# A change to a kernel

A Trainium2 kernel in Tile for eight cores. Each change is traced through the code before it is run; then its result is given, and at the end why.

## The inputs

From the reference program:

~~~python
kernel_name = 'mk_hybrid_d1_jaxref_r8_ff60ff'
~~~

The reference program's inputs, by name, type and shape, before any split over the cores:

~~~text
L0_attn_a_x: bfloat16 [8, 256, 256]
L0_attn_a_q_a_w: bfloat16 [192, 256]
L0_attn_a_q_b_w: bfloat16 [2048, 192]
L0_attn_a_kv_a_w: bfloat16 [128, 256]
L0_attn_a_kv_b_w: bfloat16 [3072, 64]
L0_attn_a_o_w: bfloat16 [256, 2048]
L0_attn_b_wq: bfloat16 [256, 16, 128]
L0_attn_b_wk: bfloat16 [256, 16, 128]
L0_attn_b_wv: bfloat16 [256, 16, 128]
L0_attn_b_wo: bfloat16 [16, 128, 256]
L0_ffn_Wg: bfloat16 [8, 256, 256]
L0_ffn_Wu: bfloat16 [8, 256, 256]
L0_ffn_Wd: bfloat16 [8, 256, 256]
L0_ffn_Wr: bfloat16 [256, 8]
L0_ffn_temperature: bfloat16 [1]
~~~

## The kernel

This version passes the check below.

~~~python
from collections import deque
import numpy as np
import ml_dtypes
from concourse import mybir
import concourse.bass as bass
F = mybir.dt.float32
B = mybir.dt.bfloat16
A = mybir.ActivationFunctionType
O = mybir.AluOpType
E = mybir.EngineType
BF = ml_dtypes.bfloat16
CENTER = 1.0 / np.e
LOWER = 0.5 - np.log(4.0 / 3.0)
def input_shard_spec():
    return {"L0_attn_a_x": (("core_a", "core_b", "hbm"), None, None)}
def _consts():
    ident = np.eye(128, dtype=np.float32)
    perm = np.zeros((128, 384), np.float32)
    for j in range(64):
        perm[j, j] = perm[j, 64 + j] = 1.0
        perm[64 + j, 128 + j] = perm[64 + j, 192 + j] = 1.0
    for i in range(32):
        for base in (256, 320):
            perm[64 + 2 * i + 1, base + 2 * i] = -1.0
            perm[64 + 2 * i, base + 2 * i + 1] = 1.0
    t = np.arange(256, dtype=np.float32)[None, :]
    tha = (1.0 / 10000.0 ** (np.arange(0, 64, 2, dtype=np.float32) / 64)).astype(np.float32)
    anga = tha[(np.arange(128) % 64) // 2][:, None] * t
    thb = np.power(np.float32(10000.0), -np.arange(64, dtype=np.float32) / 64)
    angb = thb[np.arange(128) % 64][:, None] * t
    c0 = np.concatenate([ident, perm], 1).astype(BF)
    c1 = np.concatenate([np.cos(anga), np.sin(anga), np.cos(angb), np.sin(angb), -np.sin(angb)], 1).astype(BF)
    return c0, c1
def kernel(tc, ins, outs):
    nc = tc.nc
    V, S, G, T = nc.vector, nc.scalar, nc.gpsimd, nc.tensor
    out = outs[0]
    c0, c1 = _consts()
    c0d = nc.inline_tensor(c0, name="const_perm")
    c1d = nc.inline_tensor(c1, name="const_rope")
    with tc.sbuf_pool(name="wts", bufs=1) as wp, tc.sbuf_pool(name="acts", bufs=1) as ap_, \
            tc.sbuf_pool(name="work", bufs=4) as wk, tc.sbuf_pool(name="work6", bufs=6) as wk6, tc.sbuf_pool(name="work8", bufs=8) as w8, tc.sbuf_pool(name="work2", bufs=2) as w2p, tc.sbuf_pool(name="small", bufs=4) as sm, tc.psum_pool(name="ps", bufs=8) as pp:
        def ps(shape, dt=F):
            return pp.tile(shape, dt, tag="ps", name="ps")
        def bc(ap, n):
            return ap.unsqueeze(1).to_broadcast([128, n, ap.shape[-1]])
        x0 = ap_.tile([128, 2, 256], B, name="x0")
        nc.sync.dma_start(out=x0[:], in_=ins["L0_attn_a_x"][0].rearrange("(t p) e -> p t e", p=128))
        C0 = wp.tile([128, 512], B, name="C0")
        nc.scalar.dma_start(out=C0[:], in_=c0d[:, :])
        kva = wp.tile([128, 256], B, name="kva")
        nc.sync.dma_start(out=kva[:], in_=ins["L0_attn_a_kv_a_w"][:, :])
        qa = wp.tile([96, 2, 256], B, name="qa")
        nc.scalar.dma_start(out=qa[:], in_=ins["L0_attn_a_q_a_w"].rearrange("(t p) e -> p t e", p=96))
        kvb = ins["L0_attn_a_kv_b_w"].rearrange("(h j) c -> j h c", j=192)
        bd = wp.tile([128, 16, 128], B, name="bd")
        nc.scalar.dma_start(out=bd[0:64, :, 0:64], in_=kvb[0:64])
        qb = [wp.tile([128, 4, 192], B, name=f"qb{g}") for g in range(4)]
        qbv = ins["L0_attn_a_q_b_w"].rearrange("(h p) r -> p h r", p=128)
        C1 = wp.tile([128, 5, 256], B, name="C1")
        c1v = c1d[:, :].rearrange("p (a t) -> p a t", a=5)
        for g in range(4):
            nc.sync.dma_start(out=qb[g][:], in_=qbv[:, g * 4:(g + 1) * 4, :])
            if g == 0:
                nc.sync.dma_start(out=C1[:, 0:2, :], in_=c1v[:, 0:2, :])
        ow = [ap_.tile([128, 2048], B, name=f"ow{c}", tag=f"big{c}") for c in range(2)]
        for c in range(2):
            nc.sync.dma_start(out=ow[c][:], in_=ins["L0_attn_a_o_w"].rearrange("(c p) f -> c p f", p=128)[c])
        kvbv = wp.tile([128, 16, 64], B, name="kvbv")
        nc.sync.dma_start(out=kvbv[:], in_=kvb[64:192])
        wr = wp.tile([128, 2, 8], B, name="wr")
        nc.sync.dma_start(out=wr[:], in_=ins["L0_ffn_Wr"].rearrange("(c p) e -> p c e", p=128))
        tmp_t = wp.tile([128, 1], B, name="tmp_t")
        nc.sync.dma_start(out=tmp_t[:], in_=ins["L0_ffn_temperature"][None, :].to_broadcast([128, 1]))
        wg = wp.tile([128, 2, 8, 256], B, name="wg")
        wu = wp.tile([128, 2, 8, 256], B, name="wu")
        wd = wp.tile([128, 2, 8, 256], B, name="wd")
        for e0 in (0, 4):
            for wt, nm in ((wg, "L0_ffn_Wg"), (wu, "L0_ffn_Wu"), (wd, "L0_ffn_Wd")):
                for c in range(2):
                    nc.sync.dma_start(out=wt[:, c, e0:e0 + 4, :],
                                      in_=ins[nm][e0:e0 + 4].rearrange("e (c p) f -> c p e f", p=128)[c])
        nc.sync.dma_start(out=C1[:, 2:5, :], in_=c1v[:, 2:5, :])
        wq = wp.tile([128, 2, 2, 16, 64], B, name="wq")
        wk_ = wp.tile([128, 2, 2, 16, 64], B, name="wk")
        wv = wp.tile([128, 2, 2048], B, name="wv")
        wo = wp.tile([128, 16, 256], B, name="wo")
        for wt, nm in ((wq, "L0_attn_b_wq"), (wk_, "L0_attn_b_wk")):
            src = ins[nm].rearrange("(c p) h (eo d) -> c p eo h d", p=128, eo=2)
            for c in range(2):
                for eo in range(2):
                    nc.sync.dma_start(out=wt[:, c, eo], in_=src[c][:, eo])
        nc.sync.dma_start(out=wv[:], in_=ins["L0_attn_b_wv"].rearrange("(c p) h d -> p c (h d)", p=128))
        nc.sync.dma_start(out=wo[:], in_=ins["L0_attn_b_wo"].rearrange("h p m -> p h m"))
        ident = C0[:, 0:128]
        perm = C0[:, 128:512]
        cosa, sina, cosb = C1[:, 0, :], C1[:, 1, :], C1[:, 2, :]
        sinpm = C1[:, 3:5, :]
        def manual():
            m = tc.manual_schedule(engines={E.PE, E.Activation, E.DVE, E.Pool})
            m.__enter__()
            return m
        msched = [manual()]
        wrm = wp.tile([128, 512], B, name="wrm")
        V.memset(wrm[:], 0.0)
        mhalf = wp.tile([128, 1], F, name="mhalf")
        G.memset(mhalf[:], -0.5)
        G.memset(bd[0:64, :, 64:128], 0.0)
        G.memset(bd[64:128, :, 0:64], 0.0)
        m8c = [wp.tile([128, 8], F, name=f"m8c{i}") for i in range(2)]
        for m in m8c:
            V.memset(m[:], -2.0)
        cbias = wp.tile([128, 1], F, name="cbias")
        V.memset(cbias[:], 0.5 - CENTER)
        dmy = wp.tile([128, 1], F, name="dmy")
        V.memset(dmy[:], 0.0)
        cv = ap_.tile([128, 2, 65], B, name="cv")
        G.memset(cv[:, :, 64:65], 1.0)
        vs = [ap_.tile([128, 16, 129], B, name=f"vs{t}") for t in range(2)]
        for t in range(2):
            G.memset(vs[t][:, :, 128:129], 1.0)
        wr32 = wp.tile([128, 2, 8], F, name="wr32")
        id32 = wp.tile([128, 128], F, name="id32")
        hrtmp = wp.tile([128, 1], F, name="hrtmp")
        def preload(func):
            S.activation(sm.tile([128, 1], F, name="dmo", tag="dmo")[:], dmy[:], func)
        pw_ = ps([128, 512])
        def warm(n):
            for _ in range(n):
                T.matmul(pw_[:], lhsT=wrm[:, 0:128], rhs=wrm[:], start=True, stop=True)
        bg = deque()
        log = []
        def emit(f):
            log.append(f)
            f()
        def tick(n=1):
            for _ in range(n):
                if bg:
                    emit(bg.popleft())
        def flush():
            while bg:
                tick()
        def ln_ops(xt, xn):
            st = sm.tile([128, 6], F, name="st", tag="st")
            mv = sm.tile([128, 2], F, name="mv", tag="mv")
            rs = sm.tile([128, 1], F, name="rs", tag="rs")
            return [
                lambda: V.bn_stats(st[:], xt),
                lambda: V.bn_aggr(mv[:], st[:]),
                lambda: (V.tensor_scalar(rs[:], mv[:, 1:2], 1e-5, None, op0=O.add),
                         G.tensor_tensor(rs[:], rs[:], mhalf[:], op=O.pow)),
                lambda: V.tensor_scalar(xn[:], xt, mv[:, 0:1], rs[:], op0=O.subtract, op1=O.mult),
            ]
        def lnT(xn, xnT, x32=None):
            pt = ps([128, 2, 128], xn.dtype)
            for c in range(2):
                T.transpose(pt[:, c, :], xn[:, c * 128:(c + 1) * 128], ident if x32 is None else id32[:])
            S.copy(xnT, pt[:])
            if x32 is not None:
                V.tensor_copy(x32, pt[:])
        def route_ops(x32, t, wb):
            def tl(nm, n=8):
                return sm.tile([128, n], F, name=nm, tag="r_" + nm)
            th, nd, m1, w0, mx, mr, fb, se = [tl(n) for n in ("th", "nd", "m1", "w0", "mx", "mr", "fb", "se")]
            tt = tl("tt", 16)
            ws, ne, S1 = [tl(n, 1) for n in ("ws", "ne", "S1")]
            w = sm.tile([128, 8], B, name="w", tag="r_w")
            def spread(e0):
                pw = ps([128, 4, 128])
                for j in range(4):
                    T.matmul(pw[:, j, :], lhsT=w[:, e0 + j:e0 + j + 1].to_broadcast([128, 128]), rhs=ident, start=True, stop=True)
                S.copy(wb[:, e0:e0 + 4, :], pw[:])
            def first():
                z = ps([128, 8])
                for c in range(2):
                    T.matmul(z[:], lhsT=x32[:, c, :], rhs=wr32[:, c, :], start=c == 0, stop=c == 1)
                S.activation(th[:], z[:], A.Tanh, scale=hrtmp[:])
            return [
                first,
                lambda: (S.activation(nd[:], th[:], A.Abs, scale=0.5, bias=cbias[:]),
                         V.tensor_scalar(m1[:], th[:], 2.0 * LOWER - 1.0, None, op0=O.is_ge)),
                lambda: (S.activation(tt[:, 0:8], nd[:], A.Tanh, scale=5.0),
                         S.activation(tt[:, 8:16], nd[:], A.Tanh, scale=0.5 / 0.3),
                         V.scalar_tensor_tensor(m1[:], th[:], 0.0, m1[:], op0=O.is_le, op1=O.mult)),
                lambda: V.tensor_scalar(tt[:], tt[:], 1.0, 0.5, op0=O.add, op1=O.mult),
                lambda: V.reciprocal(tt[:], tt[:]),
                lambda: (V.max(mx[:], tt[:, 8:16]),
                         V.scalar_tensor_tensor(w0[:], tt[:, 0:8], 1.0, m1[:], op0=O.subtract, op1=O.mult, accum_out=ws[:])),
                lambda: V.tensor_copy(m8c[t][:, 0:2], mx[:, 0:2]),
                lambda: (V.match_replace(out=mr[:], in_to_replace=m8c[t][:], in_values=tt[:, 8:16], imm_value=1.0),
                         V.tensor_scalar(ne[:], ws[:], 1e-8, None, op0=O.is_lt)),
                lambda: V.tensor_tensor(fb[:], tt[:, 8:16], mr[:], op=O.subtract),
                lambda: V.scalar_tensor_tensor(se[:], fb[:], ne[:], w0[:], op0=O.mult, op1=O.add, accum_out=S1[:]),
                lambda: V.tensor_scalar(S1[:], S1[:], 1e-8, None, op0=O.max),
                lambda: V.reciprocal(S1[:], S1[:]),
                lambda: V.tensor_scalar(w[:], se[:], S1[:], None, op0=O.mult),
                lambda: spread(0),
                lambda: spread(4),
            ]
        def gu(xnT, e, hU, between=lambda: None):
            pg = ps([128, 2, 2, 128])
            for i, wt in enumerate((wg, wu)):
                for f in range(2):
                    for c in range(2):
                        T.matmul(pg[:, i, f, :], lhsT=wt[:, c, e, f * 128:(f + 1) * 128], rhs=xnT[:, c, :], start=c == 0, stop=c == 1)
            between()
            sg = wk6.tile([128, 2, 128], B, name="sg", tag="s1")
            S.activation(sg[:], pg[:, 0], A.Silu)
            between()
            V.tensor_tensor(hU[:], pg[:, 1], sg[:], op=O.mult)
        def weigh(en, hT, hU, wb, e):
            en.tensor_tensor(hT[:], hU[:], bc(wb[:, e, :], 2), op=O.mult)
        def down(po, hT, e):
            for f in range(2):
                T.matmul(po[:], lhsT=hT[:, f, :], rhs=wd[:, f, e, :], start=e == 0 and f == 0, stop=e == 7 and f == 1)
        def ffn_plain(xs, xo):
            for t in range(2):
                xn = w2p.tile([128, 256], F, name="xnp", tag="accP0")
                xnT = wk.tile([128, 2, 128], B, name="xnTp", tag="t1")
                x32 = w2p.tile([128, 2, 128], F, name="x32p", tag="accP1")
                wb = wk.tile([128, 8, 128], B, name="wbp", tag="wbp", bufs=1)
                for op in ln_ops(xs[t][:], xn):
                    op()
                lnT(xn, xnT[:], x32[:])
                for op in route_ops(x32, t, wb):
                    op()
                po = ps([128, 256])
                for e in range(8):
                    hT = wk.tile([128, 2, 128], B, name="hTp", tag="t2")
                    gu(xnT, e, hT)
                    weigh(V, hT, hT, wb, e)
                    down(po, hT, e)
                V.tensor_tensor(xo[t][:], po[:], xs[t][:], op=O.add)
        def ffn(xs, xo, first, mid, guard=None, GN=4):
            N = 16
            xn = [w2p.tile([128, 256], F, name="xn32", tag="xn32") for _ in range(2)]
            xnT = [w2p.tile([128, 2, 128], B, name="xnT", tag="xnTf") for _ in range(2)]
            x32 = [w2p.tile([128, 2, 128], F, name="x32", tag="x32") for _ in range(2)]
            wb = [w2p.tile([128, 8, 128], B, name="wb", tag="wb") for _ in range(2)]
            hU, hT, po = {}, {}, {}
            first(xn[0])
            lnT(xn[0], xnT[0][:], x32[0][:])
            log.clear()
            l1, r0, r1 = ln_ops(xs[1][:], xn[1]), route_ops(x32[0], 0, wb[0]), route_ops(x32[1], 1, wb[1])
            bg.extend([l1[0], r0[0], l1[1], l1[2], r0[1], r0[2], l1[3]] + r0[3:])
            todo_w, todo_d = deque(), deque()
            n = 0
            while n < N or todo_w or todo_d:
                if n == 4:
                    emit(lambda: lnT(xn[1], xnT[1][:], x32[1][:]))
                if n == 5:
                    bg.extend(r1)
                mid(n)
                if guard is not None and n == GN:
                    def redo(done=list(log)):
                        for op in ln_ops(xs[0][:], xn[0]):
                            op()
                        lnT(xn[0], xnT[0][:], x32[0][:])
                        for f in done:
                            f()
                    guard(redo)
                nd = len(todo_d)
                for _ in range(min(2, len(todo_w)) if n >= 5 else 0):
                    m = todo_w.popleft()
                    hT[m] = wk.tile([128, 2, 128], B, name="hT", tag="s3")
                    weigh(G if m % 2 == 0 and m < 14 else V, hT[m], hU.pop(m), wb[m // 8], m % 8)
                    todo_d.append(m)
                if n < N:
                    hU[n] = w8.tile([128, 2, 128], B, name="hU", tag="s2")
                    todo_w.append(n)
                    emit(lambda h=hU[n], t=n // 8, e=n % 8: gu(xnT[t], e, h, lambda: tick(2)))
                    if n == N - 1:
                        preload(A.Exp)
                for _ in range(min(2, nd)):
                    m = todo_d.popleft()
                    t, e = divmod(m, 8)
                    if e == 0:
                        po[t] = ps([128, 256])
                    down(po[t], hT.pop(m), e)
                    if e == 7:
                        V.tensor_tensor(xo[t][:], po[t][:], xs[t][:], op=O.add)
                tick(2)
                n += 1
            flush()
        warm(6)
        xnA = [w2p.tile([128, 256], B, name="xnb", tag="xnb") for t in range(2)]
        la, lb = [ln_ops(x0[:, t, :], xnA[t]) for t in range(2)]
        la[0](); lb[0](); la[1](); lb[1](); la[2](); lb[2]()
        V.tensor_copy(bd[64:128, :, 64:128], ident[64:128, 64:128].unsqueeze(1).to_broadcast([64, 16, 64]))
        la[3](); lb[3]()
        qaT = wp.tile([128, 2, 256], B, name="qaT")
        kw = wp.tile([128, 2, 384], B, name="kw")
        for c in range(2):
            pk = ps([128, 384])
            T.matmul(pk[:], lhsT=kva[:, c * 128:(c + 1) * 128], rhs=perm, start=True, stop=True)
            S.copy(kw[:, c, :], pk[:])
        pt = ps([128, 2, 192], B)
        for c in range(2):
            for t in range(2):
                T.transpose(pt[:, c, t * 96:(t + 1) * 96], qa[:, t, c * 128:(c + 1) * 128], ident[0:96, 0:96])
        S.copy(qaT[:, :, 0:192], pt[:])
        S.copy(qaT[:, :, 192:256], pt[:, :, 128:192])
        warm(2)
        xnTa = ap_.tile([128, 2, 256], B, name="xnTa")
        for t in range(2):
            lnT(xnA[t], xnTa[:, :, t * 128:(t + 1) * 128])
        w2a = [wp.tile([128, 2, 4, 64], B, name=f"w2a{g}") for g in range(4)]
        w2b = [wp.tile([128, 4, 64], B, name=f"w2b{g}") for g in range(4)]
        def w2prep(g):
            pa = ps([128, 4, 2, 64])
            for j in range(4):
                T.matmul(pa[:, j], lhsT=qb[g][:, j, 0:128], rhs=bd[:, 4 * g + j, :], start=True, stop=True)
            pb = ps([128, 4, 64])
            for j in range(4):
                for k in range(2):
                    T.matmul(pb[64 * k:64 * k + 64, j], lhsT=qb[g][:, j, 128:192], rhs=bd[:, 4 * g + j, 64 * k:64 * k + 64], start=True, stop=True)
            S.copy(w2a[g][:].rearrange("p k h d -> p h k d"), pa[:])
            V.tensor_copy(w2b[g][:], pb[:])
        pq = ps([128, 2, 256])
        for m in range(2):
            for c in range(2):
                T.matmul(pq[:, m, :], lhsT=qaT[:, c, m * 128:(m + 1) * 128], rhs=xnTa[:, c, :], start=c == 0, stop=c == 1)
        xq = ap_.tile([128, 2, 256], B, name="xq")
        S.copy(xq[:], pq[:])
        w2prep(0)
        pkk = ps([128, 2, 256])
        pkc = ps([128, 512])
        for m in range(2):
            for c in range(2):
                T.matmul(pkk[:, m, :], lhsT=kw[:, c, (m + 1) * 128:(m + 2) * 128], rhs=xnTa[:, c, :], start=c == 0, stop=c == 1)
        for c in range(2):
            T.matmul(pkc[:, 0:256], lhsT=kw[:, c, 0:128], rhs=xnTa[:, c, :], start=c == 0, stop=c == 1)
        for t in range(2):
            for c in range(2):
                T.matmul(pkc[:, 256 + t * 64:256 + (t + 1) * 64], lhsT=xnTa[:, c, t * 128:(t + 1) * 128], rhs=kw[:, c, 0:64], start=c == 0, stop=c == 1)
        kc = ap_.tile([128, 256], B, name="kc")
        k1 = ap_.tile([128, 256], B, name="k1")
        k2 = ap_.tile([128, 256], B, name="k2")
        kt_ = ap_.tile([128, 4, 256], B, name="kt")
        V.tensor_tensor(kt_[:, 0:2, :], pkk[:], bc(cosa, 2), op=O.mult)
        V.tensor_tensor(kt_[:, 2:4, :], pkk[:], bc(sina, 2), op=O.mult)
        S.copy(kc[:], pkc[:, 0:256])
        S.copy(cv[:, :, 0:64], pkc[:, 256:384].rearrange("p (t c) -> p t c", t=2))
        V.tensor_tensor(k1[:], kt_[:, 0, :], kt_[:, 3, :], op=O.add)
        V.tensor_tensor(k2[:], kt_[:, 2, :], kt_[:, 1, :], op=O.subtract)
        owT = [ap_.tile([128, 8, 256], B, name=f"owT{i}", tag=f"big{2 + i}") for i in range(2)]
        wvo = wp.tile([128, 8, 256], B, name="wvo")
        def prep_owT(g):
            po = ps([128, 4, 256], B)
            for j in range(4):
                h = g * 4 + j
                for c in range(2):
                    T.transpose(po[:, j, c * 128:(c + 1) * 128], ow[c][:, h * 128:(h + 1) * 128], ident)
            S.copy(owT[g // 2][:, (g % 2) * 4:(g % 2) * 4 + 2, :], po[:, 0:2])
            V.tensor_copy(owT[g // 2][:, (g % 2) * 4 + 2:(g % 2) * 4 + 4, :], po[:, 2:4])
        def prep_wvo(g):
            pw = ps([128, 2, 256])
            for j in range(2):
                h = 4 * g + 2 * j
                T.matmul(pw[0:64, j, :], lhsT=kvbv[:, h, :], rhs=owT[h // 8][:, h % 8, :], start=True, stop=True)
                T.matmul(pw[64:128, j, :], lhsT=kvbv[:, h + 1, :], rhs=owT[h // 8][:, h % 8 + 1, :], start=True, stop=True)
            (S.copy if g % 2 else V.tensor_copy)(wvo[:, 2 * g:2 * g + 2, :], pw[:])
        pta, on, oTa, ptb, onb, oTb = [], [], [], [], [], []
        def alloc_a():
            pta[:] = [ap_.tile([128, 2, 256], B, name=f"pta{h}", tag=f"pt{h}") for h in range(16)]
            on[:] = [ap_.tile([128, 16, 64], B, name=f"ona{t}", tag=f"on{t}") for t in range(2)]
            oTa[:] = [ap_.tile([128, 8, 128], B, name=f"oTa{t}", tag=f"oT{t}") for t in range(2)]
        def alloc_b():
            ptb[:] = [ap_.tile([128, 384], B, name=f"ptb{h}", tag=f"pt{h}") for h in range(16)]
            onb[:] = [ap_.tile([128, 16, 128], B, name=f"onb{t}", tag=f"on{t}") for t in range(2)]
            oTb[:] = [ap_.tile([128, 16, 128], B, name=f"oTb{t}", tag=f"oT{t}") for t in range(2)]
        alloc_a()
        recA = ap_.tile([128, 2, 16], F, name="recA")
        qs = {}
        def a_q(g):
            pc, pr = ps([128, 2, 256]), ps([128, 2, 256])
            for j in range(2):
                T.matmul(pc[:, j], lhsT=w2a[g][:, 0, 2 * j:2 * j + 2, :], rhs=xq[:, 0, :], start=j == 0, stop=False)
                T.matmul(pr[:, j], lhsT=w2a[g][:, 1, 2 * j:2 * j + 2, :], rhs=xq[:, 0, :], start=j == 0, stop=False)
            for j in range(2):
                T.matmul(pc[:, j], lhsT=w2b[g][0:64, 2 * j:2 * j + 2, :], rhs=xq[0:64, 1, :], start=False, stop=j == 1)
                T.matmul(pr[:, j], lhsT=w2b[g][64:128, 2 * j:2 * j + 2, :], rhs=xq[64:128, 1, :], start=False, stop=j == 1)
            qc = wk.tile([128, 2, 256], B, name="qc", tag="t1")
            q1 = wk.tile([128, 2, 256], B, name="q1", tag="t2")
            q2 = wk.tile([128, 2, 256], B, name="q2", tag="t3")
            S.copy(qc[:], pc[:])
            V.tensor_tensor(q1[:], pr[:], bc(cosa, 2), op=O.mult)
            V.tensor_tensor(q2[:], pr[:], bc(sina, 2), op=O.mult)
            qs[g] = (qc, q1, q2)
        def a_s(p):
            sc = [ps([128, 2, 256]), ps([128, 2, 256])]
            for k in range(2):
                for n, (kk, qq) in enumerate(zip((kc, k1, k2), qs[p // 2])):
                    for h in range(2):
                        r = slice(64 * h, 64 * h + 64)
                        T.matmul(sc[h][:, k, :], lhsT=kk[r, k * 128:(k + 1) * 128], rhs=qq[r, p % 2, :], start=n == 0, stop=n == 2)
            for h in range(2):
                S.activation(pta[2 * p + h][:], sc[h][:], A.Exp)
        def a_av(t, h0, nh):
            po = ps([128, nh, 65])
            for j in range(nh):
                for k in range(2):
                    T.matmul(po[:, j, :], lhsT=pta[h0 + j][:, k, t * 128:(t + 1) * 128], rhs=cv[:, k, :], start=k == 0, stop=k == 1)
            rc = recA[:, t, h0:h0 + nh]
            V.reciprocal(rc, po[:, :, 64])
            V.tensor_tensor(on[t][:, h0:h0 + nh, :], po[:, :, 0:64], rc.unsqueeze(2).to_broadcast([128, nh, 64]), op=O.mult)
        def a_T(t, p0, np_):
            pt = ps([128, np_, 128], B)
            for j in range(np_):
                p = p0 + j
                T.transpose(pt[:, j, :], on[t][:, 2 * p:2 * p + 2, :], ident)
            S.copy(oTa[t][:, p0:p0 + np_, :], pt[:])
        po_a = {}
        def a_o(t, p0, np_, xin, xo):
            if p0 == 0:
                po_a[t] = ps([128, 256])
            for p in range(p0, p0 + np_):
                T.matmul(po_a[t][:], lhsT=oTa[t][:, p, :], rhs=wvo[:, p, :], start=p == 0, stop=p == 7)
            if p0 + np_ == 8:
                V.tensor_tensor(xo[:], po_a[t][:], xin, op=O.add)
        def xt(nm, dt=F):
            return [ap_.tile([128, 256], dt, name=f"{nm}_{t}") for t in range(2)]
        x1, x2, x3, mine = xt("x1"), xt("x2"), xt("x3"), xt("mine", B)
        a_q(0)
        w2prep(1)
        for p in range(8):
            if p == 1:
                V.tensor_copy(id32[:], ident)
                V.tensor_copy(wr32[:], wr[:])
                V.reciprocal(hrtmp[:], tmp_t[:])
                V.tensor_scalar(hrtmp[:], hrtmp[:], 0.5, None, op0=O.mult)
            if p in (1, 3, 5):
                a_q(p // 2 + 1)
            a_s(p)
            if p in (0, 2):
                w2prep(2 + p // 2)
            if p >= 1:
                a_av(0, 2 * (p - 1), 2)
            if 1 <= p <= 4:
                prep_owT(p - 1)
            if 2 <= p <= 5:
                prep_wvo(p - 2)
            if p in (3, 5, 7):
                a_av(1, 4 * ((p - 3) // 2), 4)
            if p == 5:
                a_T(0, 0, 4)
            if p == 6:
                a_o(0, 0, 4, None, None)
        preload(A.Silu)
        a_av(0, 14, 2)
        a_T(1, 0, 4)
        a_T(0, 4, 4)
        a_o(1, 0, 4, None, None)
        a_o(0, 4, 4, x0[:, 0, :], x1[0])
        def first1(xn):
            ops = ln_ops(x1[0][:], xn)
            ops[0]()
            ops[1]()
            ops[2]()
            a_av(1, 12, 4)
            ops[3]()
            a_T(1, 4, 4)
            a_o(1, 4, 4, x0[:, 1, :], x1[1])
        xnB = [w2p.tile([128, 256], B, name="xnb", tag="xnb") for t in range(2)]
        xnTb = [ap_.tile([128, 2, 128], B, name=f"xnTb{t}") for t in range(2)]
        def mid1(n):
            if n == 12:
                bg.extend(ln_ops(x2[0][:], xnB[0]))
            if n == 15:
                flush()
                lnT(xnB[0], xnTb[0][:])
        ffn(x1, x2, first1, mid1)
        alloc_b()
        recB = ap_.tile([128, 2, 16], F, name="recB")
        qk2 = [ap_.tile([128, 2, 2, 2, 256], B, name=f"qk{i}", tag=f"big{i}") for i in range(4)]
        qk = [qk2[p // 2][:, p % 2] for p in range(8)]
        def b_qk(p, t, pool_add):
            ts = slice(t * 128, (t + 1) * 128)
            pe = ps([128, 2, 2, 128])
            for i, wt in enumerate((wq, wk_)):
                for eo in range(2):
                    for c in range(2):
                        T.matmul(pe[:, i, eo, :], lhsT=wt[:, c, eo, 2 * p:2 * p + 2, :], rhs=xnTb[t][:, c, :], start=c == 0, stop=c == 1)
            qe = wk.tile([128, 4, 128], B, name="qe", tag="t1")
            ca = wk.tile([128, 2, 2, 128], B, name="ca", tag="t2")
            sb_ = wk.tile([128, 2, 2, 128], B, name="sb_", tag="t3")
            S.copy(qe[:], pe[:].rearrange("p a b t -> p (a b) t"))
            def mul():
                V.tensor_tensor(ca[:].rearrange("p a b t -> p (a b) t"), qe[:], bc(cosb[:, ts], 4), op=O.mult)
                V.tensor_tensor(sb_[:], qe[:].rearrange("p (a b) t -> p a b t", a=2), sinpm[:, :, ts].unsqueeze(1).to_broadcast([128, 2, 2, 128]), op=O.mult)
            def add():
                en = G if pool_add else V
                for eo in range(2):
                    en.tensor_tensor(qk[p][:, :, eo, ts], ca[:, :, eo, :], sb_[:, :, 1 - eo, :], op=O.add)
            return mul, add
        def b_v(t, g, eng):
            pv = ps([128, 512])
            for c in range(2):
                T.matmul(pv[:], lhsT=xnTb[t][:, c, :], rhs=wv[:, c, g * 512:(g + 1) * 512], start=c == 0, stop=c == 1)
            (S.copy if eng == "s" else V.tensor_copy)(vs[t][:, 4 * g:4 * g + 4, 0:128], pv[:].rearrange("p (h d) -> p h d", h=4))
        def b_s(p):
            sc = [ps([128, 384]), ps([128, 384])]
            for kt, (oc, qs_) in enumerate(((slice(0, 256), slice(0, 256)), (slice(256, 384), slice(128, 256)))):
                for eo in range(2):
                    for h in range(2):
                        r = slice(64 * h, 64 * h + 64)
                        T.matmul(sc[h][:, oc], lhsT=qk[p][r, 1, eo, kt * 128:(kt + 1) * 128], rhs=qk[p][r, 0, eo, qs_], start=eo == 0, stop=eo == 1)
            for h in range(2):
                pt = ptb[2 * p + h]
                S.activation(pt[:], sc[h][:], A.Exp, scale=1.0 / 128.0)
                dg = pt[:].rearrange("p (a b) -> p a b", b=128)[:, 0:3:2, :]
                G.affine_select(dg, dg, pattern=[[0, 2], [1, 128]], compare_op=O.is_ge, fill=0.0, base=0, channel_multiplier=-1)
        def b_av(t, h0, nh):
            po = ps([128, nh, 129])
            for j in range(nh):
                pt = ptb[h0 + j]
                if t == 0:
                    T.matmul(po[:, j, :], lhsT=pt[:, 0:128], rhs=vs[0][:, h0 + j, :], start=True, stop=True)
                else:
                    T.matmul(po[:, j, :], lhsT=pt[:, 128:256], rhs=vs[0][:, h0 + j, :], start=True, stop=False)
                    T.matmul(po[:, j, :], lhsT=pt[:, 256:384], rhs=vs[1][:, h0 + j, :], start=False, stop=True)
            rc = recB[:, t, h0:h0 + nh]
            V.reciprocal(rc, po[:, :, 128])
            V.tensor_tensor(onb[t][:, h0:h0 + nh, :], po[:, :, 0:128], rc.unsqueeze(2).to_broadcast([128, nh, 128]), op=O.mult)
        def b_T(t, h0, nh):
            pT = ps([128, nh, 128], B)
            for j in range(nh):
                T.transpose(pT[:, j, :], onb[t][:, h0 + j, :], ident)
            S.copy(oTb[t][:, h0:h0 + nh, :], pT[:])
        po_b = {}
        def b_o(t, h0, nh):
            if h0 == 0:
                po_b[t] = ps([128, 256])
            for h in range(h0, h0 + nh):
                T.matmul(po_b[t][:], lhsT=oTb[t][:, h, :], rhs=wo[:, h, :], start=h == 0, stop=h == 15)
            if h0 + nh == 16:
                V.tensor_tensor(x3[t][:], po_b[t][:], x2[t][:], op=O.add)
        bg.extend(ln_ops(x2[1][:], xnB[1]))
        adds = deque()
        def rope(p, t):
            mul, add = b_qk(p, t, p % 2 == 1)
            tick(1)
            mul()
            adds.append(add)
            if len(adds) > 1:
                adds.popleft()()
        for p in range(8):
            rope(p, 0)
            if p % 2 == 1:
                b_v(0, p // 2, "s")
            if p == 6:
                flush()
                lnT(xnB[1], xnTb[1][:])
        av0 = [(0, 3), (3, 3), (6, 3), (9, 3), (12, 3), (15, 1)]
        for p in range(8 + 4):
            if p < 8:
                rope(p, 1)
            if p == 8:
                adds.popleft()()
            if p < 8 and p % 2 == 1:
                b_v(1, p // 2, "v")
            if p in (3, 5, 7, 9):
                b_s(p - 3)
                b_s(p - 2)
            if p in (6, 8, 10):
                for _ in range(2 if p < 10 else 1):
                    b_av(0, *av0.pop(0))
            if p == 10:
                b_T(0, 0, 8)
        preload(A.Silu)
        b_av(1, 0, 3)
        b_av(0, *av0.pop(0))
        b_av(1, 3, 3)
        b_o(0, 0, 8)
        b_T(0, 8, 8)
        b_av(1, 6, 3)
        b_o(0, 8, 8)
        def first2(xn):
            ops = ln_ops(x3[0][:], xn)
            ops[0]()
            ops[1]()
            ops[2]()
            b_av(1, 9, 3)
            b_T(1, 0, 8)
            ops[3]()
            b_av(1, 12, 3)
            b_av(1, 15, 1)
            b_o(1, 0, 8)
            b_T(1, 8, 8)
            b_o(1, 8, 8)
        inr = [wp.tile([128, 32], F, name=f"inr{i}") for i in range(2)]
        cnt = sm.tile([128, 1], F, name="cnt")
        ones = sm.tile([128, 1], F, name="ones")
        V.memset(ones[:], 1.0)
        flag = sm.tile([1, 1], mybir.dt.int32, name="flag")
        def in_range(i, rec):
            r = rec[:].rearrange("p a b -> p (a b)")
            V.tensor_scalar(inr[i][:], r, 1e-20, None, op0=O.is_ge)
            V.scalar_tensor_tensor(inr[i][:], r, 1e20, inr[i][:], op0=O.is_le, op1=O.mult)
        def find_flag():
            in_range(0, recA)
            in_range(1, recB)
            V.tensor_tensor(inr[0][:], inr[0][:], inr[1][:], op=O.add)
            V.tensor_reduce(cnt[:], inr[0][:], axis=mybir.AxisListType.X, op=O.add)
            pf = ps([128, 1])
            T.matmul(pf[0:1, :], lhsT=cnt[:], rhs=ones[:], start=True, stop=True)
            V.tensor_scalar(flag[:], pf[0:1, :], 8191.5, None, op0=O.is_lt)
        def softmax_T(sc, dst, t, scale, causal):
            sf = w2p.tile([128, 256], F, name="sf", tag="es")
            V.tensor_scalar(sf[:], sc, scale, None, op0=O.mult)
            if causal:
                G.affine_select(sf[:], sf[:], pattern=[[-1, 256]], compare_op=O.is_ge, fill=-1e30, base=t * 128, channel_multiplier=1)
            nm = sm.tile([128, 1], F, name="nm", tag="st")
            V.tensor_reduce(nm[:], sf[:], axis=mybir.AxisListType.X, op=O.max)
            V.tensor_scalar(nm[:], nm[:], -1.0, None, op0=O.mult)
            pe = w2p.tile([128, 256], B, name="pe", tag="xnb")
            S.activation(pe[:], sf[:], A.Exp, bias=nm[:])
            for k in range(2):
                if dst(k) is not None:
                    pt = ps([128, 128], B)
                    T.transpose(pt[:], pe[:, k * 128:(k + 1) * 128], ident)
                    V.tensor_copy(dst(k), pt[:])
        def with_max():
            alloc_a()
            for p in range(8):
                if p % 2 == 0:
                    a_q(p // 2)
                for h in range(2):
                    r = slice(64 * h, 64 * h + 64)
                    for t in range(2):
                        ts = slice(t * 128, (t + 1) * 128)
                        sc = ps([128, 256])
                        for n, (kk, qq) in enumerate(zip((kc, k1, k2), qs[p // 2])):
                            T.matmul(sc[:], lhsT=qq[r, p % 2, ts], rhs=kk[r, :], start=n == 0, stop=n == 2)
                        softmax_T(sc[:], lambda k: pta[2 * p + h][:, k, ts], t, 1.0, False)
            for t in range(2):
                for h0 in range(0, 16, 4):
                    a_av(t, h0, 4)
                a_T(t, 0, 4)
                a_T(t, 4, 4)
                a_o(t, 0, 4, None, None)
                a_o(t, 4, 4, x0[:, t, :], x1[t])
            ffn_plain(x1, x2)
            alloc_b()
            xnB = [w2p.tile([128, 256], B, name="xnb", tag="xnb") for t in range(2)]
            for t in range(2):
                for op in ln_ops(x2[t][:], xnB[t]):
                    op()
                lnT(xnB[t], xnTb[t][:])
                for p in range(8):
                    mul, add = b_qk(p, t, False)
                    mul()
                    add()
                for g in range(4):
                    b_v(t, g, "v")
            for h in range(16):
                p, r = h // 2, slice(64 * (h % 2), 64 * (h % 2) + 64)
                for t in range(2):
                    ts = slice(t * 128, (t + 1) * 128)
                    sc = ps([128, 256])
                    for eo in range(2):
                        T.matmul(sc[:], lhsT=qk[p][r, 0, eo, ts], rhs=qk[p][r, 1, eo, :], start=eo == 0, stop=eo == 1)
                    softmax_T(sc[:], lambda k: (ptb[h][:, 0:128] if k == 0 else None) if t == 0 else ptb[h][:, 128 + k * 128:256 + k * 128], t, 1.0 / 128.0, True)
            for t in range(2):
                for h0 in range(0, 15, 3):
                    b_av(t, h0, 3)
                b_av(t, 15, 1)
                b_T(t, 0, 8)
                b_T(t, 8, 8)
                b_o(t, 0, 8)
                b_o(t, 8, 8)
        def guard(redo):
            msched.pop().__exit__(None, None, None)
            with tc.If(nc.values_load(flag[0:1, 0:1], engines=[E.PE, E.Activation, E.DVE, E.Pool, E.SP], min_val=0, max_val=1) != 0):
                with tc.For_i(0, 1, iteration_sync="reg_based"):
                    with_max()
                    redo()
            msched.append(manual())
        ffn(x3, mine, first2, lambda n: find_flag() if n == 2 else None, guard)
        msched.pop().__exit__(None, None, None)
        every = [ap_.tile([128, 8, 256], B, name=f"every{t}", tag=f"big{t}") for t in range(2)]
        with tc.collective(replica_groups=[list(range(8))], shared_outs=[every[0][:], every[1][:]], sems=2) as cc:
            for t in range(2):
                cc.remote_dma_broadcast_einops(every[t][:], mine[t][:], remote_sem=cc.sems[t], repeat="R p f -> S p R f")
            for t in range(2):
                cc.wait_inc(cc.sems[t], 16, acquire=[every[t][:]])
        for t in range(2):
            nc.sync.dma_start(out=out.rearrange("r (t p) e -> t p r e", p=128)[t], in_=every[t][:])
~~~

## The check

Each version is built for the chip and then run in the instruction-level simulator with its race detector on. The run must end, and the outputs must be finite and agree with the reference within bounds. A version can fail by a data race, a semaphore race, a deadlock, NaN or inf, wrong values, a read of memory that it has not written, or a refusal by the build. The simulator fills memory that was never written with NaN and refuses most reads of bytes that still belong to an earlier tile. Tile gives a tile its slot at its first write; tiles of one tag take their slots in the order in which the code first writes them, while other ready work may be reordered; a deadlock over slots is found when the kernel is built. The race detector takes semaphore waits and drains, with what follows from them, as order. Queue order serves between TensorE's matmuls and transposes, except in the row-tile case below; on another engine it does not order a compute instruction's write after an earlier compute instruction's read, whatever the distance. It also counts as data races, when nothing orders them, two engines on one PSUM bank and 32-partition quadrant, reads included; two matmuls from different row tiles of one tiling mode into one bank and quadrant; and two Pool instructions in which different Q7 cores both read or both write the same 16 partitions, the cores being counted from each operand's start partition. A wait on an engine's compute instruction covers its earlier compute instructions. Most reads of SBUF or PSUM bytes last written under another tensor's name are refused, padding included.

## Change 1, to the kernel above

~~~diff
--- before.py
+++ after.py
@@ -39,7 +39,7 @@
     c0d = nc.inline_tensor(c0, name="const_perm")
     c1d = nc.inline_tensor(c1, name="const_rope")
     with tc.sbuf_pool(name="wts", bufs=1) as wp, tc.sbuf_pool(name="acts", bufs=1) as ap_, \
-            tc.sbuf_pool(name="work", bufs=4) as wk, tc.sbuf_pool(name="work6", bufs=6) as wk6, tc.sbuf_pool(name="work8", bufs=8) as w8, tc.sbuf_pool(name="work2", bufs=2) as w2p, tc.sbuf_pool(name="small", bufs=4) as sm, tc.psum_pool(name="ps", bufs=8) as pp:
+            tc.sbuf_pool(name="work", bufs=4) as wk, tc.sbuf_pool(name="work6", bufs=6) as wk6, tc.sbuf_pool(name="work8", bufs=10) as w8, tc.sbuf_pool(name="work2", bufs=2) as w2p, tc.sbuf_pool(name="small", bufs=4) as sm, tc.psum_pool(name="ps", bufs=8) as pp:
         def ps(shape, dt=F):
             return pp.tile(shape, dt, tag="ps", name="ps")
         def bc(ap, n):
@@ -133,9 +133,10 @@
         def emit(f):
             log.append(f)
             f()
+        replaying = []
         def tick(n=1):
             for _ in range(n):
-                if bg:
+                if bg and not replaying:
                     emit(bg.popleft())
         def flush():
             while bg:
@@ -194,9 +195,7 @@
                 lambda: V.tensor_scalar(S1[:], S1[:], 1e-8, None, op0=O.max),
                 lambda: V.reciprocal(S1[:], S1[:]),
                 lambda: V.tensor_scalar(w[:], se[:], S1[:], None, op0=O.mult),
-                lambda: spread(0),
-                lambda: spread(4),
-            ]
+            ], (lambda: spread(0), lambda: spread(4))
         def gu(xnT, e, hU, between=lambda: None):
             pg = ps([128, 2, 2, 128])
             for i, wt in enumerate((wg, wu)):
@@ -222,7 +221,8 @@
                 for op in ln_ops(xs[t][:], xn):
                     op()
                 lnT(xn, xnT[:], x32[:])
-                for op in route_ops(x32, t, wb):
+                ops, sp = route_ops(x32, t, wb)
+                for op in (*ops, *sp):
                     op()
                 po = ps([128, 256])
                 for e in range(8):
@@ -231,7 +231,7 @@
                     weigh(V, hT, hT, wb, e)
                     down(po, hT, e)
                 V.tensor_tensor(xo[t][:], po[:], xs[t][:], op=O.add)
-        def ffn(xs, xo, first, mid, guard=None, GN=4):
+        def ffn(xs, xo, first, mid, guard=None, GN=8):
             N = 16
             xn = [w2p.tile([128, 256], F, name="xn32", tag="xn32") for _ in range(2)]
             xnT = [w2p.tile([128, 2, 128], B, name="xnT", tag="xnTf") for _ in range(2)]
@@ -241,26 +241,36 @@
             first(xn[0])
             lnT(xn[0], xnT[0][:], x32[0][:])
             log.clear()
-            l1, r0, r1 = ln_ops(xs[1][:], xn[1]), route_ops(x32[0], 0, wb[0]), route_ops(x32[1], 1, wb[1])
+            l1 = ln_ops(xs[1][:], xn[1])
+            (r0, s0), (r1, s1) = [route_ops(x32[t], t, wb[t]) for t in range(2)]
             bg.extend([l1[0], r0[0], l1[1], l1[2], r0[1], r0[2], l1[3]] + r0[3:])
             todo_w, todo_d = deque(), deque()
             n = 0
             while n < N or todo_w or todo_d:
-                if n == 4:
+                if n == 5:
                     emit(lambda: lnT(xn[1], xnT[1][:], x32[1][:]))
-                if n == 5:
+                if n == 7:
                     bg.extend(r1)
+                if n == 12:
+                    flush()
+                    for f in s1:
+                        emit(f)
                 mid(n)
                 if guard is not None and n == GN:
                     def redo(done=list(log)):
                         for op in ln_ops(xs[0][:], xn[0]):
                             op()
                         lnT(xn[0], xnT[0][:], x32[0][:])
+                        replaying.append(1)
                         for f in done:
                             f()
+                        replaying.pop()
                     guard(redo)
+                if n == 8:
+                    for f in s0:
+                        emit(f)
                 nd = len(todo_d)
-                for _ in range(min(2, len(todo_w)) if n >= 5 else 0):
+                for _ in range(min(2, len(todo_w)) if n >= 9 else 0):
                     m = todo_w.popleft()
                     hT[m] = wk.tile([128, 2, 128], B, name="hT", tag="s3")
                     weigh(G if m % 2 == 0 and m < 14 else V, hT[m], hU.pop(m), wb[m // 8], m % 8)
@@ -464,9 +474,9 @@
         xnB = [w2p.tile([128, 256], B, name="xnb", tag="xnb") for t in range(2)]
         xnTb = [ap_.tile([128, 2, 128], B, name=f"xnTb{t}") for t in range(2)]
         def mid1(n):
-            if n == 12:
+            if n == 14:
                 bg.extend(ln_ops(x2[0][:], xnB[0]))
-            if n == 15:
+            if n == 17:
                 flush()
                 lnT(xnB[0], xnTb[0][:])
         ffn(x1, x2, first1, mid1)
@@ -602,6 +612,7 @@
             in_range(1, recB)
             V.tensor_tensor(inr[0][:], inr[0][:], inr[1][:], op=O.add)
             V.tensor_reduce(cnt[:], inr[0][:], axis=mybir.AxisListType.X, op=O.add)
+        def find_flag2():
             pf = ps([128, 1])
             T.matmul(pf[0:1, :], lhsT=cnt[:], rhs=ones[:], start=True, stop=True)
             V.tensor_scalar(flag[:], pf[0:1, :], 8191.5, None, op0=O.is_lt)
@@ -676,7 +687,7 @@
                     with_max()
                     redo()
             msched.append(manual())
-        ffn(x3, mine, first2, lambda n: find_flag() if n == 2 else None, guard)
+        ffn(x3, mine, first2, lambda n: find_flag() if n == 2 else find_flag2() if n == 6 else None, guard)
         msched.pop().__exit__(None, None, None)
         every = [ap_.tile([128, 8, 256], B, name=f"every{t}", tag=f"big{t}") for t in range(2)]
         with tc.collective(replica_groups=[list(range(8))], shared_outs=[every[0][:], every[1][:]], sems=2) as cc:
~~~

### Trace

1. The hunks, in order.
 - Pool `work8` goes from `bufs=8` to `bufs=10`. Its only tag is `s2` (`hU`, [128,2,128] bf16, 512 B per partition).
 - `replaying` is added, and `tick` pops nothing while it is non-empty.
 - `route_ops` now returns 13 ops plus a pair of `spread` lambdas (PSUM tag `ps`, tile `wb`).
 - `ffn_plain` unpacks the pair and runs both parts.
 - `GN` goes from 4 to 8.
 - In `ffn`, the second `lnT` moves to n=5, `r1` to n=7, `s1` to n=12, `s0` to n=8 after the guard, and weighing starts at n=9. The redo sets and clears `replaying`.
 - `mid1` moves from 12 and 15 to 14 and 17.
 - `find_flag` is split; `find_flag2` (`pf`, `flag`) runs at n=6.

2. Space: growth is 2 × 512 = 1024 B. Rough sums per partition are: weights about 89,400; acts about 72,800; `work` 14,336 + 2,048; `work6` 3,072; `work8` 5,120; `work2` 16,384; `small` about 2,700. The total is near 205,900 B against about 208 KiB, so about 7 KB remains. This closes.

3. Python shape of the new return: `], (lambda: spread(0), lambda: spread(4))` makes a tuple of list and pair. `ops, sp = route_ops(...)` and `(r0, s0), (r1, s1) = [...]` both unpack it, and no third caller is printed. `r0[3:]` still follows the first three ops.

4. Does the `hU` ring hold with weighing delayed to n=9? Iterations 0 to 8 write hU[0..8], nine of ten slots. At n=9, weigh 0 and 1 are emitted before hU[9], which takes the tenth slot. At n=10, weigh 2 and 3 come first, and hU[10] takes a slot freed by weigh 0 or weigh 1, both emitted at n=9. From there two leave and one enters per trip. By n=15 weighs 0 to 13 are out, and n=16 does 14 and 15. With eight buffers, hU[8] at n=8 would have waited on a weigh not yet emitted; `bufs=10` removes that.

5. `hT` (tag `s3`, four buffers): n=9 writes 0 and 1. At n=10, `nd` is 2, weighs 2 and 3 make four live, and then downs 0 and 1 run. At n=11, hT 4 and 5 reuse slots whose `down` came at n=10. Downs 6 and 7 fall at n=13, 8 and 9 at n=14, 14 and 15 at n=17. At most four are live.

6. Is `wb` written before each weigh? For t=0, `s0` is emitted at n=8, while the first weigh of m<8 is at n=9. For t=1, m=8 is weighed at n=13 (two per trip from 9), and `s1` is emitted at n=12 after `flush()`. `spread` reads `w`, the last op of `r0`/`r1`. The first queue holds 4 + 13 = 17 ops at six per trip (`between` twice with `tick(2)`, plus `tick(2)`), so it empties at n=2. `r1` starts at n=7, 13 ops: six at 7, six at 8, one at 9. Both `w` tiles precede their spreads.

7. `mid1`: x2[0] is written at the down of m=7, n=13, and its `ln_ops` are queued at n=14, after it. The four ops drain inside `gu(14)`. The `lnT` at n=17 is reached because at the top of n=17 `todo_d` still holds 14 and 15. It therefore runs before `xnTb[0]` is read by `rope(p, 0)`.

8. The guard at n=8 of the second `ffn`. The log holds `gu` 0 to 7, the 17 early ops, the `lnT` of xn[1] and the first six of `r1`. Seven `r1` ops remain in `bg`. Could the replay swallow them into the conditional branch? A replayed `gu` calls `tick(2)`, which tests `if bg and not replaying`; `replaying.append(1)` precedes the loop and `replaying.pop()` follows it. The seven stay for the main path. No logged function calls `flush`, so its `while bg` cannot spin.

9. Order within the replay: `emit` appends `gu` before the ops that tick inside it. The replay therefore runs whole `gu`s, each followed by its ticked ops. Those ops depend on earlier ops and `x32`, not on the middle of a `gu`. `l1[3]` was popped at n=1, before the `lnT` of n=5, and that `lnT` precedes `r1[0]` (reads x32[1]) at n=7. The dependency order is kept.

10. Does everything read after the branch get recomputed in it? hU[0..7], xnT, x32 and `w` of r0 are all written by logged functions. Of `r1`, the tiles th, nd, m1, tt, mx, w0 and ws come from ops 0 to 5, all logged. Op 6 onward (`m8c[1]` copy, mr, ne, fb, se, S1, w) runs only after the branch, so the `m8c[1]` that `ffn_plain` overwrote is written again before `match_replace` reads it. `s0` follows the guard and needs no replay.

11. Routing tag slots (four each). For `r_th` the first writes are: ffn1 r0, ffn1 r1, ffn2 r0, ffn2 r1, then `ffn_plain` twice. The last two reuse the slots of ffn1, both released. For `r_mr` and `r_w`: ffn1 twice, ffn2 r0, plain twice, ffn2 r1; at most four live with ffn2 r0 kept for the replay. No slot cycle arises. The `st`/`mv`/`rs` tiles of `l1` lived across the branch before too, and their first-write order is unchanged.

12. Could the replay find `hU` or `sg` slots missing? `hU` objects are rewritten in place, eight of ten slots. `sg` is a fresh tile per call from six, released by the multiply in that `gu`. `ffn_plain` uses tags `t1`, `t2`, `accP0`, `accP1` and `wbp`, not `s2` or `wb`.

13. PSUM: every tile is at most one bank. `pw` in `spread` is 4 × 128 × 4 = 2048 B. At n=12, `pw` coexists with `po[0]` and lately used `pg`s; few are open at once out of eight. `po[0]` lives n=10 to 13, `po[1]` n=14 to 17. Two live tiles never share a bank, which answers, between different tiles, the bank-collision hazard the Trainium skill's PSUM page describes.

14. `find_flag2`: `cnt` is written at n=2 from `recA` and `recB`, and `ones` is memset earlier. `flag` is written at n=6, before `values_load` at n=8. Neither `cnt` nor `flag` shares a tag with another tile. The matmul writes `pf[0:1, :]` and Vector reads that row only.

15. New operands: the ops moved are the same instructions on the same engines; GpSimd still touches only SBUF in `weigh` and `pow`. Semaphores for the moved order are generated from tile accesses.

16. Weighing: the riskiest new access is the partly executed `r1` straddling the guard, closed by `if bg and not replaying` and the logged first six ops. The next is the `hU` ring, closed by `bufs=10`. No fault was found, so the forecast is that the version passes.

Verdict before the run: it passes the check (chance of passing: 88 in 100).

### Result

The version passed the check.

## Why change 1 passed

A near version read memory that it had not written, or went out of bounds:

~~~text
concourse.bass_interp.WorkerFailure: Worker process crashed during simulation: 1 (exit code 1), 2 (exit code 1), 3 (exit code 1), 4 (exit code 1), 5 (exit code 1), 6 (exit code 1), 7 (exit code 1), 8 (exit code 1)
Worker 1 raised RuntimeError: Attempt to read data for sbuf tensor x2_0_334 (id: 90) accessed memory that's uninitialized
(The other workers' errors are in this exception's `raised`, and on stderr.)
~~~

From that version to this one:

~~~diff
--- before.py
+++ after.py
@@ -134,7 +134,8 @@
             log.append(f)
             f()
+        replaying = []
         def tick(n=1):
             for _ in range(n):
-                if bg:
+                if bg and not replaying:
                     emit(bg.popleft())
         def flush():
@@ -261,6 +262,8 @@
                             op()
                         lnT(xn[0], xnT[0][:], x32[0][:])
+                        replaying.append(1)
                         for f in done:
                             f()
+                        replaying.pop()
                     guard(redo)
                 if n == 8:
@@ -472,7 +475,7 @@
         xnTb = [ap_.tile([128, 2, 128], B, name=f"xnTb{t}") for t in range(2)]
         def mid1(n):
-            if n == 12:
+            if n == 14:
                 bg.extend(ln_ops(x2[0][:], xnB[0]))
-            if n == 15:
+            if n == 17:
                 flush()
                 lnT(xnB[0], xnTb[0][:])
~~~

The tightest place is the reader of `x2[0]`. Weighing now starts at n=9, two per trip. The downs therefore run 0 and 1 at n=10, 2 and 3 at n=11, 4 and 5 at n=12, 6 and 7 at n=13. `if e == 7` then adds into `x2[0]` at n=13, its first write.

`mid1` queues `ln_ops(x2[0][:], xnB[0])` at n=14, so the `tick(2)` calls in `gu` for n=14 emit its reads after that write. At n=17 `todo_d` still holds 14 and 15, so the loop body runs and `lnT` is emitted.

The near version kept `if n == 12`. The `tick(2)` inside `gu` for n=12 would emit `V.bn_stats(st[:], xt)` on `x2[0]` a trip before its write. The message names `x2_0_334` as uninitialized; the reading instruction is likely that `bn_stats`. In the starting kernel, weighing began at n=5, so down 7 fell at n=9 and `n == 12` was safe.

The deciding rule is the check's: a read needs an earlier write, and code order fixes which comes first. The `replaying` lines also differ, but the message does not concern them. No run shown has the `mid1` repair without them.

On a chip. No chip run of this version is shown, and a pass in the simulator leaves that open.

The trace in hindsight. Step 7 decided it: it placed the write of x2[0] at n=13 and the queueing at n=14, exactly the gap the near version lacked. Step 16 ranked the replay and the `hU` ring above it, though step 7 had closed the access that actually broke. Step 10 is false in one detail: `xnT[0]` and `x32[0]` are not written by logged functions, because their first `lnT` is called directly and not through `emit`; `redo` rewrites them itself with `lnT(xn[0], xnT[0][:], x32[0][:])`, so the step's conclusion stands. Step 12's list of tags leaves out `s1`, which `ffn_plain` takes through `gu`. The pass settles the build doubts about space (recounted near 205,900 B) and slot cycles in steps 2, 4, 5 and 11. Whether the `tc.If` arm executed is not shown, so the values computed by the replay in steps 8 to 10 rest on the code alone. Step 13's "few open at once" was not counted.

To carry over. When a software pipeline's consumer stage is delayed, recompute the trip of its final write and compare it with every hook tied to a fixed trip number, such as `mid1`, that reads the result.
